# A change to a kernel

A Trainium2 kernel in Tile. Each change is traced through the code before it is run; then its result is given, and at the end why.

## The inputs

From the reference program:

~~~python
kernel_name = 'mk_flamingo_gated_d1_seqx_r4_ea8c8d'
~~~

The reference program's inputs, by name, type and shape:

~~~text
x: float32 [8, 256, 1024]
ctx_4096: float32 [8, 256, 1024]
g_xattn: float32 [1]
g_ffn: float32 [1]
L0_ffn_rmsnorm_weight: float32 [1024]
L0_ffn_Wg: float32 [2752, 1024]
L0_ffn_Wu: float32 [2752, 1024]
L0_ffn_Wd: float32 [1024, 2752]
~~~

## The kernel

This version passes the check below.

~~~python
from contextlib import ExitStack
import numpy as np
import concourse.bass as bass
import concourse.tile as tile
from concourse import mybir
from concourse.masks import make_identity
from concourse._compat import with_exitstack
F32 = mybir.dt.float32
F16 = mybir.dt.float16
BF16 = mybir.dt.bfloat16
AF = mybir.ActivationFunctionType
ALU = mybir.AluOpType
AX = mybir.AxisListType
P = 128
B, L, D, I = 8, 256, 1024, 2752
HC = 512
NU = B * D // HC
NIT = 22
IPAD = NIT * P
NT = B * L // P
MAGIC = 12582912.0
NEG = -3.0e38
QMAX = 127.0
CHUNKS = [(c, min(512, I - c)) for c in range(0, I, 512)]
NCH = len(CHUNKS)
LOW = 10 ** 6
C_FQ, C_FK, C_V, C_W0, C_W1, C_I, C_O = 0, 512, 1024, 1280, 1536, 1792, 2304
C_N = 2304 + 3 * 128
def dft_constants():
    n = 256
    f = np.arange(128)[:, None]
    l = np.arange(n)[None, :]
    ang = 2 * np.pi * ((f * l) % n) / n
    co, si = np.cos(ang), np.sin(ang)
    alt = (-1.0) ** np.arange(n)
    fq = np.concatenate([co, -si])
    fq[0] = alt
    fk = fq.copy()
    fk[128] = 1.0
    fk[128, 255] -= 256.0
    fv = np.concatenate([co[:, :128] + np.outer(co[:, 255], alt[:128]),
                         -si[:, :128] - np.outer(si[:, 255], alt[:128])])
    fv[:, 127] -= fv.sum(1)
    fw0 = np.concatenate([co[:, :128], -si[:, :128]])
    fw1 = fw0.copy()
    fw0[128] = alt[:128]
    w = np.full((128, 1), 2.0 / n)
    w[0] = 1.0 / n
    ir, ii = co * w, -si * w
    ir[0] = alt / n
    o_re, o0_im, o1_im = co[:, :128] * w, -si[:, :128] * w, -si[:, :128] * w
    o0_im[0] = -alt[:128] / n
    two = lambda m: np.concatenate([m.T[:128], m.T[128:]], axis=1)
    t = np.concatenate([two(fq), two(fk), fv.T, fw0.T, fw1.T, ir, ii, o_re, o0_im, o1_im], axis=1)
    assert t.shape == (128, C_N)
    return np.ascontiguousarray(t.astype(np.float32))
@with_exitstack
def gated_block(ctx: ExitStack, tc: tile.TileContext, x, ctxt, g_x, g_f, w_rms, wg, wu, wd, cst, out):
    nc = tc.nc
    PS = bass.MemoryType.PSUM
    keep = ctx.enter_context(tc.tile_pool(name="keep", bufs=1))
    dram = ctx.enter_context(tc.tile_pool(name="dram", bufs=1, space=bass.MemoryType.DRAM))
    x1_d = [dram.tile([L, D], F32, name=f"x1_d{b}") for b in range(B)]
    wuq_d = [dram.tile([n, D], F16, name=f"wuq_d{j}") for j, (_, n) in enumerate(CHUNKS)]
    wdq_d = [dram.tile([P, IPAD], F16, name=f"wdq_d{j}") for j in range(D // P)]
    wsgu_d = dram.tile([2 * NIT, P], F32, name="wsgu_d")
    wsd_d = dram.tile([D // P, P], F32, name="wsd_d")
    wgT = keep.tile([P, 8, I], F16, name="wgT")
    tgx = keep.tile([P, 1], F32, name="tgx")
    tgf = keep.tile([P, 1], F32, name="tgf")
    negmag = keep.tile([P, 1], F32, name="negmag")
    posmag = keep.tile([P, 1], F32, name="posmag")
    nmean2 = keep.tile([P, NT], F32, name="nmean2")
    sq2 = keep.tile([P, NT], F32, name="sq2")
    a2 = keep.tile([P, NT], F32, name="a2")
    ws_gu = keep.tile([P, 2 * NIT], F32, name="ws_gu")
    ws_d = keep.tile([P, D // P], F32, name="ws_d")
    g0 = keep.tile([P, 2], F32, name="g0")
    nc.gpsimd.dma_start(g0[:, 0:1], g_x.partition_broadcast(P))
    nc.gpsimd.dma_start(g0[:, 1:2], g_f.partition_broadcast(P))
    nc.vector.memset(negmag, -MAGIC)
    nc.vector.memset(posmag, MAGIC)
    nc.vector.memset(ws_gu, 1.0)
    nc.scalar.activation(tgx, g0[:, 0:1], AF.Tanh)
    nc.scalar.activation(tgf, g0[:, 1:2], AF.Tanh)
    tc.keep_in_program_order(nc.scalar.preload_act_table_set("natural_log_exp_and_others"))
    def at(p, fn, *a):
        tc.cur_priority = p
        return fn(*a)
    def absmax(dst, t):
        nc.vector.tensor_reduce(dst, t, AX.X, ALU.max, apply_absolute_value=True)
    ph1 = ExitStack()
    pool = lambda n, b, **k: ph1.enter_context(tc.tile_pool(name=n, bufs=b, **k))
    pk = pool("pk", 2)
    pq = pool("pq", 1)
    pp = pool("pp", 2)
    pS = pool("pS", 3)
    pt = pool("pt", 4)
    px = pool("px", 3)
    pY = pool("pY", 2)
    p1 = pool("p1", 1)
    st = pool("st", 3)
    sq = pool("sq", 2)
    sx = pool("sx", 4)
    sm = pool("sm", 3)
    cp = pool("cp", 1)
    psA = pool("psA", 2, space=PS)
    psC = pool("psC", 2, space=PS)
    psW = pool("psW", 2, space=PS)
    psO = pool("psO", 2, space=PS)
    ct = cp.tile([P, C_N], F32, name="ct")
    ident = cp.tile([P, P], F32, name="ident")
    zrow = cp.tile([1, HC], F32, name="zrow")
    last = cp.tile([P, D], BF16, name="last")
    pick = cp.tile([P, B], BF16, name="pick")
    def col(base, k, n=128):
        return ct[:, base + k * n: base + (k + 1) * n]
    def mm(ps, pairs):
        for n, (lhsT, rhs) in enumerate(pairs):
            nc.tensor.matmul(ps, lhsT, rhs, start=(n == 0), stop=(n == len(pairs) - 1))
    def rsqrt_cols(v, n, tag, bufs=2):
        lv = sm.tile([P, n], F32, tag=tag + "l", name=tag + "l", bufs=bufs)
        nc.scalar.activation(lv, v, AF.Ln)
        r = sm.tile([P, n], F32, tag=tag + "r", name=tag + "r", bufs=bufs)
        nc.scalar.activation(r, lv, AF.Exp, scale=-0.5)
        t = sm.tile([P, n], F32, tag=tag + "t", name=tag + "t", bufs=bufs)
        nc.vector.tensor_tensor(t, r, r, ALU.mult)
        nc.vector.tensor_tensor(t, t, v, ALU.mult)
        nc.vector.tensor_scalar(t, t, -0.5, 1.5, ALU.mult, ALU.add)
        nc.vector.tensor_tensor(r, r, t, ALU.mult)
        return r
    def constants():
        nc.sync.dma_start(ct[:, :C_V], cst[:, :C_V])
        nc.sync.dma_start(ct[:, C_V:], cst[:, C_V:])
        make_identity(nc, ident)
        nc.vector.memset(zrow, 0.0)
    def last_rows():
        v = pt.tile([P, 2, HC], F32, tag="t", name="v")
        r = pt.tile([P, 2, HC], F32, tag="t", name="r")
        v, r = (t.rearrange("p a b -> p (a b)") for t in (v, r))
        h = p1.tile([P, D], BF16, tag="junk", name="h")
        nc.gpsimd.memset(v, 0.0)
        nc.gpsimd.memset(last, 0.0)
        for j in range(3):
            nc.sync.dma_start(v[32 * j:32 * j + B], ctxt[:, L - 1, :])
        nc.vector.tensor_tensor(pick, ident[:, 0:B], ident[:, 32:32 + B], ALU.add)
        nc.vector.tensor_tensor(pick, pick, ident[:, 64:64 + B], ALU.add)
        nc.scalar.copy(h, v)
        nc.gpsimd.tensor_copy(last[0:32], h[0:32])
        nc.gpsimd.tensor_tensor(r, v, h, ALU.subtract)
        nc.scalar.copy(last[32:64], r[32:64])
        nc.scalar.copy(h, r)
        nc.gpsimd.tensor_tensor(r, r, h, ALU.subtract)
        nc.scalar.copy(last[64:96], r[64:96])
    def scales(am, rows, n, w):
        nc.vector.tensor_scalar(w, am[:rows, 0:n], 1.0 / QMAX, 1e-8, ALU.mult, ALU.max)
        r = sm.tile([P, 2], F32, tag="wr", name="wr")
        nc.vector.reciprocal(r[:rows, 0:n], w)
        return r
    def quantise(dst, src, r, rows):
        nc.scalar.activation(src, src, AF.Identity, bias=posmag[:rows], scale=r)
        nc.scalar.activation(dst, src, AF.Identity, bias=negmag[:rows])
    def prep_gu(it):
        rows = min(P, I - it * P)
        am = sm.tile([P, 4], F32, tag="wam", name="wam")
        nats = []
        for j, src in enumerate((wg, wu)):
            nat = st.tile([P, D], F32, tag="nat", name="nat")
            nc.sync.dma_start(nat[:rows], src[it * P: it * P + rows, :])
            absmax(am[:rows, j:j + 1], nat[:rows])
            nats.append(nat)
        r = scales(am, rows, 2, ws_gu[:rows, it:it + NIT + 1:NIT])
        for j, nat in enumerate(nats):
            q16 = sq.tile([P, D], F16, tag="q16", name="q16")
            quantise(q16[:rows], nat[:rows], r[:rows, j:j + 1], rows)
            if j:
                nc.sync.dma_start(wuq_d[it // 4][it % 4 * P: it % 4 * P + rows, :], q16[:rows])
            else:
                nc.sync.dma_start_transpose(wgT[:, :, it * P: it * P + rows], q16[:rows])
    def prep_d(dt):
        parts, cols = [], []
        for c0 in range(0, I, D):
            n = min(D, I - c0)
            nat = st.tile([P, D], F32, tag="nat", name="natd")
            nc.sync.dma_start(nat[:, :n], wd[dt * P:(dt + 1) * P, c0:c0 + n])
            parts.append(nat[:, :n])
            cols.append((c0, n))
        am = sm.tile([P, 4], F32, tag="wam", name="wamd")
        for j, t in enumerate(parts):
            absmax(am[:, j + 1:j + 2], t)
        nc.vector.tensor_reduce(am[:, 0:1], am[:, 1:1 + len(parts)], AX.X, ALU.max)
        r = scales(am, P, 1, ws_d[:, dt:dt + 1])[:, 0:1]
        for t, (c0, n) in zip(parts, cols):
            q16 = sq.tile([P, D], F16, tag="q16", name="q16d")
            quantise(q16[:, :n], t, r, P)
            m = n
            if c0 + n == I:
                m = IPAD - c0
                nc.vector.memset(q16[:, n:m], 0.0)
            nc.sync.dma_start(wdq_d[dt][:, c0:c0 + m], q16[:, :m])
    def rows_of(src, n, dst):
        ps = psO.tile([P, HC], F32, tag="o", name="wsp")
        nc.tensor.transpose(ps[:n, :P], src, ident)
        t = sm.tile([P, P], F32, tag="wsT", name="wsT", bufs=1)
        nc.vector.tensor_copy(t[:n], ps[:n, :P])
        nc.sync.dma_start(dst, t[:n])
    def load_batch(b):
        xt = px.tile([P, 2, D], F32, tag="xt", name="xt")
        nc.sync.dma_start(xt, x[b].rearrange("(t p) c -> p t c", p=P))
        mv = sm.tile([P, 2, 2], F32, tag="mv", name="mv")
        junk = p1.tile([P, D], F16, tag="junk", name="junk")
        nm = sm.tile([P, 2], F32, tag="nm", name="nm")
        for t in range(2):
            nc.scalar.activation(junk, xt[:, t], AF.Identity, accum_out=mv[:, 0, t:t + 1])
        nc.vector.tensor_scalar(nm, mv[:, 0], -1.0 / D, None, ALU.mult)
        for t in range(2):
            nc.scalar.activation(junk, xt[:, t], AF.Square, bias=nm[:, t:t + 1], accum_out=mv[:, 1, t:t + 1])
        v = sm.tile([P, 2], F32, tag="var", name="var")
        nc.vector.tensor_scalar(v, mv[:, 1], 1.0 / D, 1e-5, ALU.mult, ALU.add)
        r = rsqrt_cols(v, 2, "ln1")
        s1 = sx.tile([P, 2, 2], F32, tag="s1", name="s1")
        return dict(xt=xt, nm=nm, r=r, s1=s1)
    def load_half(u):
        c0 = u["h"] * HC
        kt = pk.tile([P, 2, HC], F32, tag="kt", name="kt")
        nc.sync.dma_start(kt, ctxt[u["b"], :, c0:c0 + HC].rearrange("(t p) c -> p t c", p=P))
        u.update(kt=kt)
    def twice(ap):
        return ap.unsqueeze(1).to_broadcast([P, 2, HC])
    def prod(u, v, eng=None):
        t = pt.tile([P, 2, HC], F32, tag="t", name="t")
        (eng or nc.vector).tensor_tensor(t, twice(u), v, ALU.mult)
        return t
    def comb(dst, a, b_, op):
        nc.gpsimd.tensor_tensor(dst, a, b_, op)
    def spectra(u):
        c0 = u["h"] * HC
        xt, kt = u["xt"], u["kt"]
        q = pq.tile([P, 2, HC], F32, tag="q", name="q")
        for t in range(2):
            nc.gpsimd.tensor_scalar(q[:, t], xt[:, t, c0:c0 + HC], u["nm"][:, t:t + 1], u["r"][:, t:t + 1], ALU.add, ALU.mult)
        S = pS.tile([P, 3, HC], F32, tag="S", name="S")
        V = pS.tile([P, 2, HC], F32, tag="V", name="V")
        for blk in range(2):
            ps = psA.tile([P, HC], F32, tag="a", name="kf")
            mm(ps, [(col(C_FK, 2 * t + blk), kt[:, t]) for t in range(2)])
            nc.scalar.copy(S[:, blk], ps)
        nc.sync.dma_start(S[1:P, 2], S[1:P, 0])
        nc.sync.dma_start(S[0:1, 2], S[0:1, 1])
        for blk in range(2):
            ps = psA.tile([P, HC], F32, tag="a", name="vf")
            mm(ps, [(col(C_V, blk), kt[:, 1])])
            nc.scalar.copy(V[:, blk], ps)
        ts = []
        for blk in range(2):
            ps = psA.tile([P, HC], F32, tag="a", name="qf")
            mm(ps, [(col(C_FQ, 2 * t + blk), q[:, t]) for t in range(2)])
            ts.append(prod(ps, S[:, 0:2]))
        PP = pp.tile([P, 2, HC], F32, tag="PP", name="PP")
        comb(PP[:, 0], ts[0][:, 0], ts[1][:, 1], ALU.add)
        comb(PP[:, 1], ts[1][:, 0], ts[0][:, 1], ALU.subtract)
        nc.sync.dma_start(S[0:1, 1], zrow)
        u.update(S=S, V=V, PP=PP)
    def select(u):
        W = pp.tile([P, 4, 256], F32, tag="W", name="W")
        for c in range(0, 4, 2):
            select_pair(u["PP"], c, W[:, c:c + 2])
        u.update(W=W)
    def select_pair(PP, c, W):
        ps = psC.tile([P, 2, 256], F32, tag="c", name="corr")
        mxs = sm.tile([P, 2, 24], F32, tag="mxs", name="mxs")
        nc.gpsimd.memset(mxs, NEG)
        for j in range(2):
            mm(ps[:, j], [(PP[:, k, (c + j) * P:(c + j + 1) * P], ct[:, C_I + 256 * k:C_I + 256 * k + 256]) for k in range(2)])
        for j in range(2):
            r1 = pp.tile([P, 256], F32, tag="r1", name="r1")
            nc.vector.max(mxs[:, j, 0:8], ps[:, j])
            nc.vector.match_replace(r1, mxs[:, j, 0:8], ps[:, j], NEG)
            nc.vector.max(mxs[:, j, 13:21], r1)
            nc.vector.match_replace(W[:, j], mxs[:, j, 8:16], r1, NEG)
        e = sm.tile([P, 2, 16], F32, tag="e", name="e")
        nc.vector.tensor_tensor(e, mxs[:, :, 0:16], mxs[:, :, 0:1].to_broadcast([P, 2, 16]), ALU.subtract)
        nc.scalar.activation(e, e, AF.Exp)
        s = sm.tile([P, 2], F32, tag="s", name="s")
        nc.vector.tensor_reduce(s, e, AX.X, ALU.add)
        nc.scalar.activation(s, s, AF.Ln)
        nb = sm.tile([P, 2], F32, tag="nb", name="nb")
        nc.vector.scalar_tensor_tensor(nb, s, -1.0, mxs[:, :, 0], ALU.mult, ALU.subtract)
        E = pp.tile([P, 2, 256], F32, tag="E", name="E")
        for j in range(2):
            nc.scalar.activation(E[:, j], ps[:, j], AF.Exp, bias=nb[:, j:j + 1])
        nc.vector.scalar_tensor_tensor(W, W, -1.0e38, E, ALU.is_le, ALU.mult)
    def transpose_w(u):
        WT = p1.tile([P, 2, HC], F32, tag="WT", name="WT")
        for j in range(2):
            ps = psO.tile([P, HC], F32, tag="o", name="wt")
            for c in range(4):
                nc.tensor.transpose(ps[:, c * P:(c + 1) * P], u["W"][:, c, j * P:(j + 1) * P], ident)
            nc.scalar.copy(WT[:, j], ps)
        u.update(WT=WT)
    def aggregate(u):
        WT, S, V = u["WT"], u["S"], u["V"]
        Y0 = pY.tile([P, 2, HC], F32, tag="Y0", name="Y0")
        Y1 = pY.tile([P, 2, HC], F32, tag="Y1", name="Y1")
        def wf(base, j, blk):
            ps = psW.tile([P, HC], F32, tag="w", name="wf")
            mm(ps, [(col(base, blk), WT[:, j])])
            return ps
        w0r = wf(C_W0, 0, 0)
        a = prod(w0r, V)
        c = prod(w0r, S[:, 1:3])
        w0i = wf(C_W0, 0, 1)
        b_ = prod(w0i, V)
        comb(Y1[:, 0], a[:, 0], b_[:, 1], ALU.add)
        comb(Y1[:, 1], a[:, 1], b_[:, 0], ALU.subtract)
        d = prod(w0i, S[:, 0:2])
        comb(Y0[:, 0], c[:, 1], d[:, 1], ALU.add)
        comb(Y0[:, 1], c[:, 0], d[:, 0], ALU.subtract)
        w1s = p1.tile([P, HC], F32, tag="w1s", name="w1s")
        nc.scalar.copy(w1s, wf(C_W1, 1, 0))
        e = prod(w1s, V, nc.gpsimd)
        comb(Y0, Y0, e, ALU.add)
        f = prod(wf(C_W1, 1, 1), V)
        comb(Y0[:, 0], Y0[:, 0], f[:, 1], ALU.add)
        comb(Y0[:, 1], Y0[:, 1], f[:, 0], ALU.subtract)
        u.update(Y=(Y0, Y1))
    def inverse(u):
        c0 = u["h"] * HC
        for t in (1, 0):
            Y = u["Y"][t]
            ps = psO.tile([P, HC], F32, tag="o", name="o")
            mm(ps, [(pick[:, u["b"]:u["b"] + 1].to_broadcast([P, P]), last[:, c0:c0 + HC]),
                    (col(C_O, 0), Y[:, 0]), (col(C_O, 1 + t), Y[:, 1])])
            xs = u["xt"][:, t, c0:c0 + HC]
            nc.vector.scalar_tensor_tensor(xs, ps, tgx, xs, ALU.mult, ALU.add, accum_out=u["s1"][:, t, u["h"]:u["h"] + 1])
        if u["h"]:
            finish(u["b"], u["xt"], u["s1"])
            if u["b"] in (5, 7):
                norm2(0 if u["b"] == 5 else 6, u["b"] + 1)
    def finish(b, xt, s1):
        nc.sync.dma_start(x1_d[b].rearrange("(t p) c -> p t c", p=P), xt)
        nm = nmean2[:, 2 * b:2 * b + 2]
        nc.vector.tensor_tensor(nm, s1[:, :, 0], s1[:, :, 1], ALU.add)
        nc.vector.tensor_scalar(nm, nm, -1.0 / D, None, ALU.mult)
        junk = p1.tile([P, D], F16, tag="junk", name="junk")
        for t in range(2):
            nc.scalar.activation(junk, xt[:, t], AF.Square, bias=nm[:, t:t + 1], accum_out=sq2[:, 2 * b + t:2 * b + t + 1])
    def norm2(b0, b1):
        n = 2 * (b1 - b0)
        ss = sq2[:, 2 * b0:2 * b1]
        v = sm.tile([P, n], F32, tag=f"v2{n}", name="v2", bufs=1)
        nc.vector.tensor_scalar(v, ss, 1.0 / D, 1e-5, ALU.mult, ALU.add)
        r = rsqrt_cols(v, n, f"ln2{n}", 1)
        u = sm.tile([P, n], F32, tag=f"u2{n}", name="u2", bufs=1)
        nc.vector.tensor_tensor(u, r, r, ALU.mult)
        nc.vector.tensor_tensor(u, u, ss, ALU.mult)
        nc.vector.tensor_scalar(u, u, 1.0 / D, 1e-6, ALU.mult, ALU.add)
        r2 = rsqrt_cols(u, n, f"ln3{n}", 1)
        nc.vector.tensor_tensor(a2[:, 2 * b0:2 * b1], r, r2, ALU.mult)
    units = []
    def load(n):
        if n < NU:
            b, h = divmod(n, 2)
            u = dict(b=b, h=h)
            u.update(load_batch(b) if h == 0 else {k: units[-1][k] for k in ("xt", "nm", "r", "s1")})
            load_half(u)
            units.append(u)
    def pri(n, stage):
        return 10000 + 10000 * n + 2000 * stage
    load(0)
    constants()
    load(1)
    last_rows()
    for it in range(NIT):
        at(LOW + 1000 * it, prep_gu, it)
    for dt in range(D // P):
        at(LOW + 100000 + 1000 * dt, prep_d, dt)
    for n in range(NU + 3):
        for k, stage, fn in ((2, 2, transpose_w), (3, 3, inverse), (2, 2, aggregate), (1, 1, select), (0, 0, spectra)):
            if 0 <= n - k < NU:
                at(pri(n - k, stage), fn, units[n - k])
        at(pri(n + 2, 0) - 1000, load, n + 2)
    tc.cur_priority = 2 * LOW
    rows_of(ws_gu, 2 * NIT, wsgu_d)
    rows_of(ws_d, D // P, wsd_d)
    ph1.close()
    pool = lambda n, b, **k: ctx.enter_context(tc.tile_pool(name=n, bufs=b, reuse_waits="tile", **k))
    f0 = pool("f0", 1)
    f3 = pool("f3", 3)
    f1 = pool("f1", 1)
    hp = pool("hp", 8)
    f2 = pool("f2", 2)
    fs = pool("fs", 3)
    wp = pool("wp", 1)
    psG = pool("psG", 3, space=PS)
    psU = pool("psU", 3, space=PS)
    psD = pool("psD", 2, space=PS)
    wr_b = f0.tile([P, D], F32, name="wr_b")
    xqT2 = [f0.tile([P, 8, P], F16, name=f"xqT{j}") for j in range(2)]
    wsg_b = f0.tile([P, I], F32, name="wsg_b")
    wsu_b = f0.tile([P, I], F32, name="wsu_b")
    wuT = [f1.tile([P, 8, n], F16, name=f"wuT{j}") for j, (_, n) in enumerate(CHUNKS)]
    wsd_b = wp.tile([P, D], F32, name="wsd_b")
    wdT = [wp.tile([P, NIT, 512], F16, name=f"wdT{j}") for j in range(2)]
    def ffn_load(tt):
        y = f0.tile([P, D], F32, tag="y", name="y")
        nc.sync.dma_start(y, x1_d[tt // 2][tt % 2 * P:(tt % 2 + 1) * P, :])
        return y
    def ffn_in(tt, y):
        nc.vector.scalar_tensor_tensor(y, y, nmean2[:, tt:tt + 1], wr_b, ALU.add, ALU.mult)
        am = fs.tile([P, 4], F32, tag="am", name="am")
        absmax(am[:, 0:1], y)
        nc.vector.tensor_tensor(am[:, 1:2], am[:, 0:1], a2[:, tt:tt + 1], ALU.mult)
        s = fs.tile([P, 1], F32, tag="s", name="s")
        nc.vector.tensor_scalar(s, am[:, 1:2], 1.0 / QMAX, 1e-8, ALU.mult, ALU.max)
        nc.vector.reciprocal(am[:, 2:3], s)
        nc.vector.tensor_tensor(am[:, 3:4], am[:, 2:3], a2[:, tt:tt + 1], ALU.mult)
        nc.scalar.activation(y, y, AF.Identity, bias=posmag, scale=am[:, 3:4])
        xq = f0.tile([P, D], F16, tag="xq", name="xq")
        nc.scalar.activation(xq, y, AF.Identity, bias=negmag)
        xqT = xqT2[tt % 2]
        nc.sync.dma_start_transpose(xqT, xq)
        return s, xqT
    def ffn_mid(tt, s, xqT, before, between):
        am = fs.tile([P, 8], F32, tag="hm", name="hm")
        hs = []
        for j, (c0, n) in enumerate(CHUNKS):
            pg = psG.tile([P, 512], F32, tag="g", name="pg")
            for k in range(8):
                nc.tensor.matmul(pg[:, :n], xqT[:, k], wgT[:, k, c0:c0 + n], start=(k == 0), stop=(k == 7))
            pu = psU.tile([P, 512], F32, tag="u", name="pu")
            for k in range(8):
                nc.tensor.matmul(pu[:, :n], xqT[:, k], wuT[j][:, k], start=(k == 0), stop=(k == 7))
            g = f3.tile([P, 512], F32, tag="g", name="g")
            nc.vector.tensor_tensor(g[:, :n], pg[:, :n], wsg_b[:, c0:c0 + n], ALU.mult)
            nc.scalar.activation(g[:, :n], g[:, :n], AF.Silu, scale=s)
            nc.gpsimd.tensor_tensor(g[:, :n], g[:, :n], wsu_b[:, c0:c0 + n], ALU.mult)
            h = hp.tile([P, 512], F32, tag="h", name="h")
            nc.vector.tensor_tensor(h[:, :n], pu[:, :n], g[:, :n], ALU.mult)
            absmax(am[:, j:j + 1], h[:, :n])
            hs.append(h)
            if before is not None:
                quant_h(before, 2 * j)
            if j in between:
                between[j]()
        sc = fs.tile([P, 4], F32, tag="sc", name="sc")
        nc.vector.tensor_reduce(sc[:, 0:1], am[:, 0:NCH], AX.X, ALU.max)
        nc.vector.tensor_tensor(sc[:, 0:1], sc[:, 0:1], s, ALU.mult)
        nc.vector.tensor_scalar(sc[:, 1:2], sc[:, 0:1], 1.0 / QMAX, 1e-8, ALU.mult, ALU.max)
        nc.vector.reciprocal(sc[:, 2:3], sc[:, 1:2])
        nc.vector.tensor_tensor(sc[:, 2:3], sc[:, 2:3], s, ALU.mult)
        nc.vector.tensor_tensor(sc[:, 3:4], sc[:, 1:2], tgf, ALU.mult)
        return dict(tt=tt, sc=sc, hs=hs)
    def quant_h(w, j0):
        for j in range(j0, min(j0 + 2, NCH)):
            if j == 0:
                w["q2"] = f1.tile([P, IPAD], F16, tag="q", name="q2")
                nc.gpsimd.memset(w["q2"][:, I:], 0.0)
            h, (c0, n) = w["hs"][j], CHUNKS[j]
            nc.scalar.activation(h[:, :n], h[:, :n], AF.Identity, bias=posmag, scale=w["sc"][:, 2:3])
            nc.vector.tensor_scalar(w["q2"][:, c0:c0 + n], h[:, :n], -MAGIC, None, ALU.add)
            if j == NCH - 1:
                w["q2T"] = f1.tile([P, NIT, P], F16, tag="q2T", name="q2T")
                nc.sync.dma_start_transpose(w["q2T"], w["q2"])
    def ffn_out(w):
        tt, sc, q2T = w["tt"], w["sc"], w["q2T"]
        for j in range(2):
            d0 = 512 * j
            xo = f2.tile([P, 512], F32, tag="xo", name="xo")
            nc.sync.dma_start(xo, x1_d[tt // 2][tt % 2 * P:(tt % 2 + 1) * P, d0:d0 + 512])
            ps = psD.tile([P, 512], F32, tag="d", name="pd")
            for k in range(NIT):
                m = min(P, I - k * P)
                nc.tensor.matmul(ps, q2T[:m, k], wdT[j][:m, k], start=(k == 0), stop=(k == NIT - 1))
            o = f3.tile([P, 512], F32, tag="g", name="o")
            nc.vector.scalar_tensor_tensor(o, ps, sc[:, 3:4], wsd_b[:, d0:d0 + 512], ALU.mult, ALU.mult)
            nc.gpsimd.tensor_tensor(xo, xo, o, ALU.add)
            nc.sync.dma_start(out[tt * P:(tt + 1) * P, d0:d0 + 512], xo)
    nc.sync.dma_start(wr_b, w_rms.partition_broadcast(P))
    nxt = [ffn_in(0, ffn_load(0))]
    flat = wsgu_d.rearrange("a b -> (a b)")
    nc.sync.dma_start(wsg_b, flat[0:I].partition_broadcast(P))
    nc.sync.dma_start(wsu_b, flat[IPAD:IPAD + I].partition_broadcast(P))
    for t, src in zip(wuT, wuq_d):
        nc.sync.dma_start_transpose(t, src)
    nc.sync.dma_start(wsd_b, wsd_d.rearrange("a b -> (a b)").partition_broadcast(P))
    for dt in range(D // P):
        nc.sync.dma_start_transpose(wdT[dt // 4][:, :, dt % 4 * P:(dt % 4 + 1) * P], wdq_d[dt])
    prev = None
    for tt in range(NT):
        cur = nxt.pop()
        between = {}
        if tt + 1 < NT:
            between = {1: lambda: nxt.append(ffn_load(tt + 1)), 3: lambda: nxt.append(ffn_in(tt + 1, nxt.pop()))}
        mid = ffn_mid(tt, *cur, prev, between)
        if prev is not None:
            ffn_out(prev)
        prev = mid
    for j in range(0, NCH, 2):
        quant_h(prev, j)
    ffn_out(prev)
_INS = ["x", "ctx_4096", "g_xattn", "g_ffn", "L0_ffn_rmsnorm_weight", "L0_ffn_Wg", "L0_ffn_Wu", "L0_ffn_Wd"]
def kernel(**inputs):
    import concourse.bacc as _bacc
    from concourse.bass_utils import run_bass_kernel_spmd as _run
    nc = _bacc.Bacc("TRN2", target_bir_lowering=False, num_devices=1)
    arrays, args = {}, []
    for name in _INS:
        a = np.ascontiguousarray(inputs[name])
        arrays[f"in_{name}_dram"] = a
        args.append(nc.dram_tensor(f"in_{name}_dram", a.shape, mybir.dt.from_np(a.dtype), kind="ExternalInput").ap())
    cst = dft_constants()
    arrays["dft_dram"] = cst
    args.append(nc.dram_tensor("dft_dram", cst.shape, F32, kind="ExternalInput").ap())
    o = nc.dram_tensor("out_0_dram", (B, L, D), F32, kind="ExternalOutput").ap()
    args.append(o.rearrange("b l d -> (b l) d"))
    with tile.TileContext(nc, schedule_with_timeline_sim=True) as tc:
        gated_block(tc, *args)
    r = _run(nc, [arrays], core_ids=[0])
    return r.results[0]["out_0_dram"]
~~~

## The check

Each version is built for the chip and then run in the instruction-level simulator with its race detector on. The run must end, and the outputs must be finite and agree with the reference within bounds. A version can fail by a data race, a semaphore race, a deadlock, NaN or inf, wrong values, a read of memory that it has not written, or a refusal by the build. The simulator fills memory that was never written with NaN and refuses most reads of bytes that still belong to an earlier tile. Tile gives a tile its slot at its first write; tiles of one tag take their slots in the order in which the code first writes them, while other ready work may be reordered; a deadlock over slots is found when the kernel is built. The race detector takes semaphore waits and drains, with what follows from them, as order. Queue order serves between TensorE's matmuls and transposes, except in the row-tile case below; on another engine it does not order a compute instruction's write after an earlier compute instruction's read, whatever the distance. It also counts as data races, when nothing orders them, two engines on one PSUM bank and 32-partition quadrant, reads included; two matmuls from different row tiles of one tiling mode into one bank and quadrant; and two Pool instructions in which different Q7 cores both read or both write the same 16 partitions, the cores being counted from each operand's start partition. A wait on an engine's compute instruction covers its earlier compute instructions. Most reads of SBUF or PSUM bytes last written under another tensor's name are refused, padding included.

## Change 1, to the kernel above

~~~diff
--- before.py
+++ after.py
@@ -24,23 +24,25 @@
 CHUNKS = [(c, min(512, I - c)) for c in range(0, I, 512)]
 NCH = len(CHUNKS)
 LOW = 10 ** 6
-C_FQ, C_FK, C_V, C_W0, C_W1, C_I, C_O = 0, 512, 1024, 1280, 1536, 1792, 2304
-C_N = 2304 + 3 * 128
+C_FQ, C_FK, C_V, C_W0, C_W1, C_I, C_O = 0, 256, 512, 768, 1024, 1280, 1792
+C_N = 1792 + 4 * 128
 def dft_constants():
     n = 256
     f = np.arange(128)[:, None]
     l = np.arange(n)[None, :]
     ang = 2 * np.pi * ((f * l) % n) / n
+    mid = np.pi * ((f * (2 * l + 1)) % (2 * n)) / n
     co, si = np.cos(ang), np.sin(ang)
+    cm, sm = np.cos(mid), np.sin(mid)
     alt = (-1.0) ** np.arange(n)
-    fq = np.concatenate([co, -si])
-    fq[0] = alt
-    fk = fq.copy()
-    fk[128] = 1.0
-    fk[128, 255] -= 256.0
-    fv = np.concatenate([co[:, :128] + np.outer(co[:, 255], alt[:128]),
-                         -si[:, :128] - np.outer(si[:, 255], alt[:128])])
+    fk = np.concatenate([cm[:, :128], -sm[:, :128]])
+    fk[128] = -alt[:128]
+    fq = fk.copy()
+    fq[0] = 0.0
+    fv = np.concatenate([cm[:, :128] + np.outer(cm[:, 255], alt[:128]),
+                         -sm[:, :128] - np.outer(sm[:, 255], alt[:128])])
     fv[:, 127] -= fv.sum(1)
+    fv = fv[:, ::-1]
     fw0 = np.concatenate([co[:, :128], -si[:, :128]])
     fw1 = fw0.copy()
     fw0[128] = alt[:128]
@@ -48,10 +50,11 @@
     w[0] = 1.0 / n
     ir, ii = co * w, -si * w
     ir[0] = alt / n
-    o_re, o0_im, o1_im = co[:, :128] * w, -si[:, :128] * w, -si[:, :128] * w
-    o0_im[0] = -alt[:128] / n
-    two = lambda m: np.concatenate([m.T[:128], m.T[128:]], axis=1)
-    t = np.concatenate([two(fq), two(fk), fv.T, fw0.T, fw1.T, ir, ii, o_re, o0_im, o1_im], axis=1)
+    o0_re, o0_im = cm[:, :128] * w, -sm[:, :128] * w
+    o1_re, o1_im = o0_re[:, ::-1], o0_im[:, ::-1].copy()
+    o0_im[0] = alt[:128] / n
+    o1_im[0] = 0.0
+    t = np.concatenate([fq.T, fk.T, fv.T, fw0.T, fw1.T, ir, ii, o0_re, o0_im, o1_re, o1_im], axis=1)
     assert t.shape == (128, C_N)
     return np.ascontiguousarray(t.astype(np.float32))
 @with_exitstack
@@ -99,7 +102,7 @@
     px = pool("px", 3)
     pY = pool("pY", 2)
     p1 = pool("p1", 1)
-    st = pool("st", 3)
+    st = pool("st", 2)
     sq = pool("sq", 2)
     sx = pool("sx", 4)
     sm = pool("sm", 3)
@@ -110,9 +113,9 @@
     psO = pool("psO", 2, space=PS)
     ct = cp.tile([P, C_N], F32, name="ct")
     ident = cp.tile([P, P], F32, name="ident")
-    zrow = cp.tile([1, HC], F32, name="zrow")
     last = cp.tile([P, D], BF16, name="last")
     pick = cp.tile([P, B], BF16, name="pick")
+    dc = cp.tile([P, B, P], BF16, name="dc")
     def col(base, k, n=128):
         return ct[:, base + k * n: base + (k + 1) * n]
     def mm(ps, pairs):
@@ -133,7 +136,7 @@
         nc.sync.dma_start(ct[:, :C_V], cst[:, :C_V])
         nc.sync.dma_start(ct[:, C_V:], cst[:, C_V:])
         make_identity(nc, ident)
-        nc.vector.memset(zrow, 0.0)
+        nc.gpsimd.memset(dc, 0.0)
     def last_rows():
         v = pt.tile([P, 2, HC], F32, tag="t", name="v")
         r = pt.tile([P, 2, HC], F32, tag="t", name="r")
@@ -145,6 +148,7 @@
             nc.sync.dma_start(v[32 * j:32 * j + B], ctxt[:, L - 1, :])
         nc.vector.tensor_tensor(pick, ident[:, 0:B], ident[:, 32:32 + B], ALU.add)
         nc.vector.tensor_tensor(pick, pick, ident[:, 64:64 + B], ALU.add)
+        nc.vector.tensor_scalar(dc[:, :, 0], pick, -256.0, None, ALU.mult)
         nc.scalar.copy(h, v)
         nc.gpsimd.tensor_copy(last[0:32], h[0:32])
         nc.gpsimd.tensor_tensor(r, v, h, ALU.subtract)
@@ -204,9 +208,15 @@
         t = sm.tile([P, P], F32, tag="wsT", name="wsT", bufs=1)
         nc.vector.tensor_copy(t[:n], ps[:n, :P])
         nc.sync.dma_start(dst, t[:n])
+    def load_halves(t, rows):
+        nc.sync.dma_start(t[:, 0], rows[:P])
+        nc.sync.dma_start(t[:, 1], rows[P:][::-1])
+    def fold(t):
+        nc.gpsimd.tensor_tensor(t[:, 2], t[:, 0], t[:, 1], ALU.add)
+        nc.gpsimd.tensor_tensor(t[:, 0], t[:, 0], t[:, 1], ALU.subtract)
     def load_batch(b):
         xt = px.tile([P, 2, D], F32, tag="xt", name="xt")
-        nc.sync.dma_start(xt, x[b].rearrange("(t p) c -> p t c", p=P))
+        load_halves(xt, x[b])
         mv = sm.tile([P, 2, 2], F32, tag="mv", name="mv")
         junk = p1.tile([P, D], F16, tag="junk", name="junk")
         nm = sm.tile([P, 2], F32, tag="nm", name="nm")
@@ -218,12 +228,13 @@
         v = sm.tile([P, 2], F32, tag="var", name="var")
         nc.vector.tensor_scalar(v, mv[:, 1], 1.0 / D, 1e-5, ALU.mult, ALU.add)
         r = rsqrt_cols(v, 2, "ln1")
+        nc.vector.tensor_tensor(nm, nm, r, ALU.mult)
         s1 = sx.tile([P, 2, 2], F32, tag="s1", name="s1")
         return dict(xt=xt, nm=nm, r=r, s1=s1)
     def load_half(u):
         c0 = u["h"] * HC
-        kt = pk.tile([P, 2, HC], F32, tag="kt", name="kt")
-        nc.sync.dma_start(kt, ctxt[u["b"], :, c0:c0 + HC].rearrange("(t p) c -> p t c", p=P))
+        kt = pk.tile([P, 3, HC], F32, tag="kt", name="kt")
+        load_halves(kt[:, 0:2], ctxt[u["b"], :, c0:c0 + HC])
         u.update(kt=kt)
     def twice(ap):
         return ap.unsqueeze(1).to_broadcast([P, 2, HC])
@@ -236,30 +247,33 @@
     def spectra(u):
         c0 = u["h"] * HC
         xt, kt = u["xt"], u["kt"]
-        q = pq.tile([P, 2, HC], F32, tag="q", name="q")
+        q = pq.tile([P, 3, HC], F32, tag="q", name="q")
         for t in range(2):
-            nc.gpsimd.tensor_scalar(q[:, t], xt[:, t, c0:c0 + HC], u["nm"][:, t:t + 1], u["r"][:, t:t + 1], ALU.add, ALU.mult)
+            nc.scalar.activation(q[:, t], xt[:, t, c0:c0 + HC], AF.Identity, bias=u["nm"][:, t:t + 1], scale=u["r"][:, t:t + 1])
         S = pS.tile([P, 3, HC], F32, tag="S", name="S")
         V = pS.tile([P, 2, HC], F32, tag="V", name="V")
-        for blk in range(2):
-            ps = psA.tile([P, HC], F32, tag="a", name="kf")
-            mm(ps, [(col(C_FK, 2 * t + blk), kt[:, t]) for t in range(2)])
-            nc.scalar.copy(S[:, blk], ps)
-        nc.sync.dma_start(S[1:P, 2], S[1:P, 0])
-        nc.sync.dma_start(S[0:1, 2], S[0:1, 1])
         for blk in range(2):
             ps = psA.tile([P, HC], F32, tag="a", name="vf")
             mm(ps, [(col(C_V, blk), kt[:, 1])])
             nc.scalar.copy(V[:, blk], ps)
+        fold(kt)
+        for blk in range(2):
+            ps = psA.tile([P, HC], F32, tag="a", name="kf")
+            more = [] if blk else [(dc[:, u["b"]], last[:, c0:c0 + HC])]
+            mm(ps, more + [(col(C_FK, blk), kt[:, 2 - 2 * blk])])
+            nc.scalar.copy(S[:, blk], ps)
+        nc.sync.dma_start(S[:, 2], S[:, 0])
+        fold(q)
         ts = []
         for blk in range(2):
             ps = psA.tile([P, HC], F32, tag="a", name="qf")
-            mm(ps, [(col(C_FQ, 2 * t + blk), q[:, t]) for t in range(2)])
+            mm(ps, [(col(C_FQ, blk), q[:, 2 - 2 * blk])])
             ts.append(prod(ps, S[:, 0:2]))
         PP = pp.tile([P, 2, HC], F32, tag="PP", name="PP")
         comb(PP[:, 0], ts[0][:, 0], ts[1][:, 1], ALU.add)
         comb(PP[:, 1], ts[1][:, 0], ts[0][:, 1], ALU.subtract)
-        nc.sync.dma_start(S[0:1, 1], zrow)
+        nc.sync.dma_start(S[0:1, 0], S[0:1, 1])
+        nc.sync.dma_start(S[0:1, 1], dc[P - 1:P].rearrange("p a b -> p (a b)").bitcast(F32))
         u.update(S=S, V=V, PP=PP)
     def select(u):
         W = pp.tile([P, 4, 256], F32, tag="W", name="W")
@@ -330,7 +344,7 @@
             Y = u["Y"][t]
             ps = psO.tile([P, HC], F32, tag="o", name="o")
             mm(ps, [(pick[:, u["b"]:u["b"] + 1].to_broadcast([P, P]), last[:, c0:c0 + HC]),
-                    (col(C_O, 0), Y[:, 0]), (col(C_O, 1 + t), Y[:, 1])])
+                    (col(C_O, 2 * t), Y[:, 0]), (col(C_O, 2 * t + 1), Y[:, 1])])
             xs = u["xt"][:, t, c0:c0 + HC]
             nc.vector.scalar_tensor_tensor(xs, ps, tgx, xs, ALU.mult, ALU.add, accum_out=u["s1"][:, t, u["h"]:u["h"] + 1])
         if u["h"]:
@@ -475,7 +489,8 @@
             o = f3.tile([P, 512], F32, tag="g", name="o")
             nc.vector.scalar_tensor_tensor(o, ps, sc[:, 3:4], wsd_b[:, d0:d0 + 512], ALU.mult, ALU.mult)
             nc.gpsimd.tensor_tensor(xo, xo, o, ALU.add)
-            nc.sync.dma_start(out[tt * P:(tt + 1) * P, d0:d0 + 512], xo)
+            rows = out[tt * P:(tt + 1) * P, d0:d0 + 512]
+            nc.sync.dma_start(rows[::-1] if tt % 2 else rows, xo)
     nc.sync.dma_start(wr_b, w_rms.partition_broadcast(P))
     nxt = [ffn_in(0, ffn_load(0))]
     flat = wsgu_d.rearrange("a b -> (a b)")
~~~

### Trace

1. Hunks in order.
 - Constants: `C_FQ..C_O` and `C_N` shrink (2688 to 2304). The `fq`, `fk`, `fv` and output tables use half-sample phases, with reversed columns in `fv`, `o1_re` and `o1_im`.
 - `st = pool("st", 2)`: tag `nat` goes from three slots to two.
 - `zrow` goes. `dc` [128, 8, 128] BF16 comes, with a Pool memset and a VectorE write of `dc[:, :, 0]`.
 - `load_halves` and `fold` are new, and `xt` and `kt` hold their second half reversed. `kt` and `q` become [P, 3, HC].
 - `load_batch` multiplies `nm` by `r`.
 - `spectra`: `q` by ScalarE, folds on Pool, `dc` matmul into the `kf` PSUM tile, and changed DMAs within `S`.
 - `inverse`: `C_O` columns `2 * t` and `2 * t + 1`.
 - `ffn_out`: odd `tt` writes reversed rows to DRAM.

2. Constant table. Widths are 7 × 256 + 4 × 128 = 2304 = `C_N`; `C_I` = 1280 plus 512 gives `C_O` = 1792. Does folding give the spectrum? For l and 255-l the half-sample angles sum to 2πf, so cosine is even and sine is odd. Block 0 reads `kt[:, 2]` (sum) and block 1 reads `kt[:, 0]` (difference), which agrees.

3. Row 0. Block 0 of K is DC and block 1 is -Nyquist, from `fk[128] = -alt[:128]`. `fq[0] = 0.0` leaves Q real 0 and Q imaginary -Nyquist. `PP[:, 0]` row 0 is then the Nyquist product, which `ir[0] = alt / n` expects. `PP[:, 1]` row 0 meets `ii` row 0, which is 0. In `aggregate`, `S[:, 2]` row 0 keeps DC, `S[0, 0]` becomes -Nyquist and `S[0, 1]` about 0. `Y0[:, 1]` row 0 is -W·(-K), matched by `o0_im[0] = alt[:128] / n`. The signs hold.

4. V and output. `fv` is reversed to match the reversed `kt[:, 1]`, and `fold` writes only `t[:, 2]` and `t[:, 0]`, so V reads raw data. `o1_re` and `o1_im` are reversed to match `xt[:, 1]`, and odd output tiles are reversed back by `rows[::-1]`. LayerNorm and the FFN work per row, so their values are unaffected.

5. `dc`. Does the subtraction reach only row 0? Column 0 of `dc[:, b]` holds -256 on partitions b, 32+b and 64+b, so only output row 0 gets -256 × the three BF16 pieces of the last row. The memset precedes the strided write and the first `spectra`. Partition 127 of `pick` is 0, so its product is -0.0 (0x8000). Viewed as F32 with a zero neighbour this is 0x00008000, a denormal near 4.6e-41, which is harmless in place of `zrow`. The source has 1024 BF16 = 512 F32 elements, equal to `S[0:1, 1]`. All bytes were written under `dc`.

6. Engine legality and order. `fold` on Pool touches SBUF only, starting at partition 0, so each core keeps its own 16 partitions. Its second instruction overwrites `t[:, 0]`, which the first read; both accesses are on Tile tiles, and Tile tracks WAR. The `S` DMAs overlap on row 0 (`S[:, 2]` reads `S[:, 0]`, later `S[0:1, 0]` is overwritten); they are tracked accesses too. The Trainium skill's DMA page says one queue does not order such DMAs, so the completion waits Tile generates from these accesses are what counts. The `nm` product follows the Square activations that read `nm`, a tracked WAR.

7. Space in phase 1, bytes per partition, small tiles rounded to 32.
 - keep 44608, pk 12288, pq 6144, pp 22528, pS 30720, pt 16384, px 24576, pY 16384.
 - p1 8192, st 8192, sq 4096, sx 128, sm about 3104, cp 9216+512+2048+32+2048 = 13856.
 - Sum: 211200, against about 208 KiB = 212992 usable on the Trainium skill's SBUF page. It fits by under 2 KB. The change is +512 net, with `st` giving back 4096.

8. That given-back slot: who holds `nat` tiles, and how many at once? `prep_gu` loads two (`for j, src in enumerate((wg, wu))`), keeps both in `nats`, and quantises both after `scales`. Two live tiles fit two slots.

9. `prep_d`, unchanged by the diff, runs `for c0 in range(0, I, D)` with I = 2752 and D = 1024.
 - c0 = 0, n = 1024: `natd` takes slot 0.
 - c0 = 1024, n = 1024: `natd` takes slot 1.
 - c0 = 2048, n = 704: a third `natd`, same `tag="nat"`, first written by `nc.sync.dma_start(nat[:, :n], ...)`, needs a third slot.
 All three stay in `parts`.

10. Can the first tile be released before the third load? Its readers are `absmax(am[:, j + 1:j + 2], t)` and then `quantise(q16[:, :n], t, r, P)`, whose first ACTIVATE reads and writes `src` and whose second reads it. That quantise takes `r` from `scales(am, ...)`. `scales` reads `am[:, 0:1]`, which is reduced from `am[:, 1:1 + len(parts)]` with `len(parts)` = 3. Column 3 of `am` comes from the third tile's absmax, which needs the third tile's DMA, and that DMA needs a slot. The second tile is held in the same way.

11. The cycle is: third DMA → release of tile 1 or 2 → quantise → `r` → absmax of tile 3 → third DMA. With three slots the third write found its own place. Priority cannot break it, because the edges are data edges, and slots of one tag are filled in code order. `prep_d` runs for all eight `dt`, the first already failing.

12. Forecast: the arithmetic, operands and space appear to hold. The reversed DRAM access patterns are the less certain new form, but nothing printed rules them out. The slot cycle in `prep_d` at `dt` = 0 exists on every schedule and is met while the kernel is being built. A deadlock over the `nat` slots is expected.

Verdict before the run: it deadlocks (chance of passing: 3 in 100).

### Result

The version deadlocked.

~~~text
DeadlockException: Deadlock detected!
Tile xo_4227 (needed by I-4228, InstDMACopy from kernel.py::484) is waiting for a slot of tag 'xo' (without tag= or offset=, a tile's tag is its name) of pool 'f2' (bufs=2); all of that tag's slots are held by xo_3981, xo_4010.
Tile natd_614 (needed by I-615, InstDMACopy from kernel.py::189) is waiting for a slot of tag 'nat' of pool 'st' (bufs=2); all of that tag's slots are held by natd_610, natd_612.
Tile q2_4311 (needed by I-4312, InstMemset from kernel.py::472) is waiting for a slot of tag 'q' of pool 'f1' (bufs=1); all of that tag's slots are held by q2_4065.
Tile q2T_4131 (needed by I-4132, InstDmaTransposeAnt from kernel.py::478) is waiting for a slot of tag 'q2T' (without tag= or offset=, a tile's tag is its name) of pool 'f1' (bufs=1); all of that tag's slots are held by q2T_3885.
Tile pg_4133 (needed by I-4134, InstMatmult from kernel.py::444) is waiting for a slot of tag 'g' of pool 'psG' (bufs=3); all of that tag's slots are held by pg_4040, pg_4071, pg_4102.
Tile pu_4142 (needed by I-4143, InstMatmult from kernel.py::447) is waiting for a slot of tag 'u' of pool 'psU' (bufs=3); all of that tag's slots are held by pu_4049, pu_4080, pu_4111.
Tile y_4838 (needed by I-4839, InstDMACopy from kernel.py::421) is waiting for a slot of tag 'y' (without tag= or offset=, a tile's tag is its name) of pool 'f0' (bufs=1); all of that tag's slots are held by y_4592.
Tile s_4654 (needed by I-4655, InstTensorScalarPtr from kernel.py::429) is waiting for a slot of tag 's' (without tag= or offset=, a tile's tag is its name) of pool 'fs' (bufs=3); all of that tag's slots are held by s_3916, s_4162, s_4408.
If the tiles on a line above must be live at the same time, raise bufs= for their tag or give some of them another tag.
  line 532, in kernel: with tile.TileContext(nc, schedule_with_timeline_sim=True) as tc:
~~~

## Trying a fix

Steps 9 to 11 found this fault: natd_614 is the 704-column third part, and natd_610 and natd_612 are the two 1024-column parts that fill bufs=2 of 'st'. Step 7's total leaves under 2 KB, too few for a third 4096-byte slot, so wd is loaded twice instead.

~~~diff
--- before.py
+++ after.py
@@ -183,17 +183,16 @@
                 nc.sync.dma_start_transpose(wgT[:, :, it * P: it * P + rows], q16[:rows])
     def prep_d(dt):
-        parts, cols = [], []
-        for c0 in range(0, I, D):
-            n = min(D, I - c0)
+        cols = [(c0, min(D, I - c0)) for c0 in range(0, I, D)]
+        def part(c0, n):
             nat = st.tile([P, D], F32, tag="nat", name="natd")
             nc.sync.dma_start(nat[:, :n], wd[dt * P:(dt + 1) * P, c0:c0 + n])
-            parts.append(nat[:, :n])
-            cols.append((c0, n))
+            return nat[:, :n]
         am = sm.tile([P, 4], F32, tag="wam", name="wamd")
-        for j, t in enumerate(parts):
-            absmax(am[:, j + 1:j + 2], t)
-        nc.vector.tensor_reduce(am[:, 0:1], am[:, 1:1 + len(parts)], AX.X, ALU.max)
+        for j, (c0, n) in enumerate(cols):
+            absmax(am[:, j + 1:j + 2], part(c0, n))
+        nc.vector.tensor_reduce(am[:, 0:1], am[:, 1:1 + len(cols)], AX.X, ALU.max)
         r = scales(am, P, 1, ws_d[:, dt:dt + 1])[:, 0:1]
-        for t, (c0, n) in zip(parts, cols):
+        for c0, n in cols:
+            t = part(c0, n)
             q16 = sq.tile([P, D], F16, tag="q16", name="q16d")
             quantise(q16[:, :n], t, r, P)
~~~

Each first-pass tile is released after its absmax, and each reloaded tile after its quantise, so in `prep_d` no `nat` tile waits for a later one. The input wd is never written, so both loads agree, and the space total stays at 211200 bytes. Three more loads per dt are added. The remaining risk is a fault in the folded spectra or reversed DMAs that the deadlock hid; the arithmetic recounted there holds. Chance of passing: 88 in 100.

The patched version was refused by the build.

~~~text
ValueError: I-161: neuron-cc cannot compile the DMA traced at kernel.py:212. Its source access pattern on in_x_dram is [[-1024, 128], [1, 1024]] ([step, count] in elements, after Bass reshaped it to match the other side), starting at element 261120. Dim 0 has a step of -1024, and only a later dim may step backwards through DRAM. Issue one DMA for each step of dim 0, or copy in forward order and reorder afterwards (a matmul with a flipped identity reverses the partitions of finite values).
  line 533, in kernel: r = _run(nc, [arrays], core_ids=[0])
~~~

### A second try, on top of the first

The run shows the first cause cured: the build passes the `nat` deadlock, and another fault that it hid now shows. I-161, from line 212, is `nc.sync.dma_start(t[:, 1], rows[P:][::-1])` for `x[0]`. Starting at 255 × 1024 = 261120, it steps -1024 over 128 rows, and those rows are dim 0 because they feed partitions. The change added that reversal. The `kt` load through the same line and the odd-`tt` store with `rows[::-1]` have the same form. A repair must give the reversed rows a forward dim outside them. A DRAM copy of two batches does so: the source is [[262144, 2], [-1024, 128], [1, 1024]]. Inputs are staged thus before phase 1; odd output tiles go to scratch and are reversed pair by pair. A flipped-identity matmul would need PSUM and evacuation instead.

~~~diff
--- before.py
+++ after.py
@@ -65,4 +65,7 @@
     dram = ctx.enter_context(tc.tile_pool(name="dram", bufs=1, space=bass.MemoryType.DRAM))
     x1_d = [dram.tile([L, D], F32, name=f"x1_d{b}") for b in range(B)]
+    xr_d = [dram.tile([2 * P, D], F32, name=f"xr_d{j}") for j in range(B // 2)]
+    kr_d = [dram.tile([2 * P, D], F32, name=f"kr_d{j}") for j in range(B // 2)]
+    ob_d = [dram.tile([2 * P, D], F32, name=f"ob_d{j}") for j in range(B // 2)]
     wuq_d = [dram.tile([n, D], F16, name=f"wuq_d{j}") for j, (_, n) in enumerate(CHUNKS)]
     wdq_d = [dram.tile([P, IPAD], F16, name=f"wdq_d{j}") for j in range(D // P)]
@@ -208,7 +211,7 @@
         nc.vector.tensor_copy(t[:n], ps[:n, :P])
         nc.sync.dma_start(dst, t[:n])
-    def load_halves(t, rows):
+    def load_halves(t, rows, back):
         nc.sync.dma_start(t[:, 0], rows[:P])
-        nc.sync.dma_start(t[:, 1], rows[P:][::-1])
+        nc.sync.dma_start(t[:, 1], back)
     def fold(t):
         nc.gpsimd.tensor_tensor(t[:, 2], t[:, 0], t[:, 1], ALU.add)
@@ -216,5 +219,5 @@
     def load_batch(b):
         xt = px.tile([P, 2, D], F32, tag="xt", name="xt")
-        load_halves(xt, x[b])
+        load_halves(xt, x[b], xr_d[b // 2][b % 2 * P:(b % 2 + 1) * P, :])
         mv = sm.tile([P, 2, 2], F32, tag="mv", name="mv")
         junk = p1.tile([P, D], F16, tag="junk", name="junk")
@@ -234,5 +237,6 @@
         c0 = u["h"] * HC
         kt = pk.tile([P, 3, HC], F32, tag="kt", name="kt")
-        load_halves(kt[:, 0:2], ctxt[u["b"], :, c0:c0 + HC])
+        b = u["b"]
+        load_halves(kt[:, 0:2], ctxt[b, :, c0:c0 + HC], kr_d[b // 2][b % 2 * P:(b % 2 + 1) * P, c0:c0 + HC])
         u.update(kt=kt)
     def twice(ap):
@@ -381,4 +385,7 @@
     def pri(n, stage):
         return 10000 + 10000 * n + 2000 * stage
+    for j in range(B // 2):
+        for dst, src in ((xr_d[j], x), (kr_d[j], ctxt)):
+            nc.sync.dma_start(dst.rearrange("(b l) d -> b l d", b=2), src[2 * j:2 * j + 2, P:, :][:, ::-1, :])
     load(0)
     constants()
@@ -490,5 +497,12 @@
             nc.gpsimd.tensor_tensor(xo, xo, o, ALU.add)
             rows = out[tt * P:(tt + 1) * P, d0:d0 + 512]
-            nc.sync.dma_start(rows[::-1] if tt % 2 else rows, xo)
+            if tt % 2:
+                r0 = tt // 2 % 2 * P
+                rows = ob_d[tt // 4][r0:r0 + P, d0:d0 + 512]
+            nc.sync.dma_start(rows, xo)
+        if tt % 4 == 3:
+            k = tt // 4
+            back = ob_d[k].rearrange("(b l) d -> b l d", b=2)[:, ::-1, :]
+            nc.sync.dma_start(out.rearrange("(b l) d -> b l d", l=L)[2 * k:2 * k + 2, P:, :], back)
     nc.sync.dma_start(wr_b, w_rms.partition_broadcast(P))
     nxt = [ffn_in(0, ffn_load(0))]
~~~

Every SBUF transfer now walks DRAM forwards, and the twelve DRAM copies step backwards only in dim 1 behind a forward batch dim. They add 12 MiB of DRAM tiles, no SBUF. Tile orders each copy against the writes and reads of its tile. The risks are a reshaped pattern that the build still refuses, and wrong values not yet seen in the folded spectra. Chance of passing: 80 in 100.

The patched version passed the check.

The run confirms that both patches together build and pass; the patched version was not run on a chip. They cure both faults. "A repair must give the reversed rows a forward dim outside them" is too strong: the message also allows one DMA per step, or a forward copy reordered afterwards. Given up are one-time loading of wd and direct reversed transfers, now staged through DRAM. Reloading only the first part would also fit two slots.

## Why change 1 failed

The rule for the first fault, given by the message, is that a tag whose tiles must be live together needs that many `bufs`. The kernel before change 1 was protected by its three slots.

The second rule comes from the refused build: dim 0 of a DMA's access pattern may not step backwards through DRAM, and only a later dim may. Before the change, `x`, `ctxt` and `out` were all walked forwards.

On a chip. The build stops while the instructions are being ordered, so no program exists and nothing reaches a chip.

The trace in hindsight. The forecast of a deadlock was right, and steps 9 to 11 decided it. The space sum of step 7 recounts to 211200. Step 12 held the reversed DRAM patterns to be the less certain form, and the doubt was justified: the first try's build refused one, so the failing version had a second fault behind the deadlock. The statement of step 12 that the operands appear to hold was therefore false for the reversed patterns. The patched version ran with the folded tables and `dc`, and its outputs agreed with the reference within bounds.

To carry over. When a change lowers a pool's `bufs`, check every function that uses the tag, including unchanged ones, and count the tiles that must be live at the same time, each from its first write to its last use. When it reverses rows in DRAM, check which dim of the DMA steps backwards.
